# A change to a kernel

A Trainium2 kernel in raw Bass. Each change is traced through the code before it is run; then its result is given, and at the end why.

## The inputs

From the reference program:

~~~python
kernel_name = 'mk_adj_preln_d2_adj_r2_2d683a'
_drawn_inputs = setup_inputs
def setup_inputs(seed: int=0):
    np.random.seed(seed)
    _w = jnp.asarray
    def _rec_inputs():
        import jax
        import jax.numpy as jnp
        _gk = jax.random.key(seed)
        x = -0.000929 + 1 * jax.random.normal(jax.random.fold_in(_gk, 1), (4096, 128), jnp.float32)
        _a = jax.random.bernoulli(jax.random.fold_in(_gk, 2), 0.00390625, (4096, 4096))
        adj = _a.astype(jnp.int32)
        return (x, adj)
    x, adj = _rec_inputs()
    def _L0_gnn_setup():
        import jax
        import jax.numpy as jnp
        import numpy as np
        from jax import lax
        N = 4096
        F = 128
        CHUNK = 64
        key = jax.random.key(seed)
        kx, ka = jax.random.split(key)
        X = jax.random.normal(kx, (N, F), dtype=jnp.float32)
        adj = jax.random.randint(ka, (N, N), 0, 2, dtype=jnp.int32)
        return {'X': X, 'adj': adj}
    _L0_gnn_all = _L0_gnn_setup()
    _L0_gnn_in = {k: v for k, v in _L0_gnn_all.items() if k in ()}
    del _L0_gnn_all
    def _L1_gnn_setup():
        import jax, jax.numpy as jnp
        import numpy as np
        NEG_INF = -9000000000000000.0
        ALPHA = 0.2
        key = jax.random.key(seed)
        k1, k2, k3, k4 = jax.random.split(key, 4)
        N, F_IN, H, D = (4096, 128, 4, 32)
        h = jax.random.normal(k1, (N, F_IN), dtype=jnp.float32)
        adj = jax.random.randint(k2, (N, N), 0, 2, dtype=jnp.int32)
        W = jax.random.normal(k3, (F_IN, H * D), dtype=jnp.float32) * (1.0 / np.sqrt(F_IN))
        a = jax.random.normal(k4, (1, H, 2 * D), dtype=jnp.float32)
        return {'h': h, 'adj': adj, 'W': W, 'a': a}
    _L1_gnn_all = _L1_gnn_setup()
    _L1_gnn_in = {k: v for k, v in _L1_gnn_all.items() if k in ('W', 'a')}
    del _L1_gnn_all
    return {'x': x, 'adj': adj, 'L1_gnn_W': _L1_gnn_in['W'], 'L1_gnn_a': _L1_gnn_in['a']}
def setup_inputs(seed=0):
    import zlib
    import numpy as np
    out = dict(_drawn_inputs(seed))
    spreads = {}
    factors = {}
    for name, (base, spread) in spreads.items():
        noise = np.random.default_rng([zlib.crc32(name.encode()), seed]).standard_normal(out[name].shape)
        drawn = base * np.exp(spread * noise) if base else spread * noise
        out[name] = jnp.asarray(drawn.astype(out[name].dtype))
    for name, factor in factors.items():
        out[name] = (out[name] * factor).astype(out[name].dtype)
    return out
~~~

## The kernel

This version passes the check below. Parts that the changes do not touch are left out, as marked.

~~~python
import numpy as np
import concourse.bass as bass
from concourse import mybir
from contextlib import ExitStack
F32 = mybir.dt.float32
BF16 = mybir.dt.bfloat16
I32 = mybir.dt.int32
ALU = mybir.AluOpType
ACT = mybir.ActivationFunctionType
AX = mybir.AxisListType
P = 128
ROUNDS = 4
# ... lines 13 to 18 stand in the diff
def emit(nc, x_dram, adj_dram, w_dram, a_dram, out_dram):
    N, F = x_dram.shape
    H, D2 = a_dram.shape[1], a_dram.shape[2]
    D = D2 // 2
    NC = N // P
    GW = 512
    NG = N // GW
    GB = GW // P
    E = F + 2 * H
# ... lines 28 to 33 stand in the diff
        return ctx.enter_context(nc.semaphore(name))
    with ctx:
        def sb(name, shape, dt, where=ctx):
            return where.enter_context(nc.sbuf_tensor(name, shape, dt))
        banks = [ctx.enter_context(nc.psum_tensor(f"bank{i}", [P, 512], F32)) for i in range(8)]
        ident = sb("ident", [P, P], F32)
        xs = sb("xs", [P, NC, F], F32)
        w_ext = sb("w_ext", [P, E], F32)
        acc = sb("acc", [P, N], F32)
        stats = sb("stats", [P, NC, 6], F32)
        mv = sb("mv", [P, NC, 2], F32)
        rstd = sb("rstd", [P, NC], F32)
        epst = sb("epst", [P, 1], F32)
        def layernorm_relu(vec, link, h, sqrt_in_ready, sqrt_done, count):
            for b in range(NC):
                last = nc.vector.bn_stats(stats[:, b, :], xs[:, b, :])
            link(last)
            for b in range(NC):
                last = nc.vector.bn_aggr(mv[:, b, :], stats[:, b, :])
            link(last)
            nc.vector.tensor_scalar(rstd[:], mv[:, :, 1], EPS, None, ALU.add).then_inc(sqrt_in_ready, 1)
            link(nc.vector.tensor_tensor(h[:], xs[:], mv[:, :, 0:1].to_broadcast([P, NC, F]), ALU.subtract))
            vec.wait_ge(sqrt_done, count)
# ... lines 57 to 59 left out
        def linker(vec, s):
            count = [0]
            def link(ins):
                count[0] += 1
                ins.then_inc(s, 1)
                vec.wait_ge(s, count[0])
            return link
        first = ExitStack()
        with first:
# ... lines 69 to 85 left out
                    def _(sp):
                        sp.dma_start(xs[:], x_view).then_inc(x_in, 16)
                        sp.dma_start(w_ext[:, 0:F], w_dram).then_inc(w_in, 16)
                        for s in range(2):
                            sp.dma_start(adjs[s][:], adj_chunks[s]).then_inc(adj_in[s], 16)
                        sp.wait_ge(a_zero, 1)
                        for k in range(2):
                            for hd in range(H):
                                sp.dma_start(a_diag[hd * D:(hd + 1) * D, k * H + hd:k * H + hd + 1],
                                             a_dram[0, hd, k * D:(k + 1) * D].unsqueeze(1)).then_inc(a_in, 16)
# ... lines 96 to 111 left out
                    def _(act):
                        act.wait_ge(wt_ps, 1)
                        nc.scalar.copy(wt[:], banks[0][:, 0:P]).then_inc(wt_sb, 1)
                        act.wait_ge(wa_ps, 1)
                        nc.scalar.copy(w_ext[:, F:E], banks[1][:, 0:2 * H]).then_inc(wa_sb, 1)
                        act.wait_ge(var_ready, 1)
                        nc.scalar.activation(rstd[:], rstd[:], ACT.Sqrt).then_inc(sqrt_done, 1)
                        act.wait_ge(wa_sb, 1)
                    @block.tensor
                    def _(pe):
                        pe.wait_ge(ident_built, 1)
                        pe.wait_ge(w_in, 16)
                        nc.tensor.transpose(banks[0][:, 0:P], w_ext[:, 0:F], ident[:]).then_inc(wt_ps, 1)
                        pe.wait_ge(wt_sb, 1)
                        pe.wait_ge(a_in, 16 * 2 * H)
                        nc.tensor.matmul(banks[1][:, 0:2 * H], wt[:], a_diag[:], start=True, stop=True).then_inc(wa_ps, 1)
                    @block.vector
                    def _(vec):
                        link = linker(vec, vec0)
                        link(nc.vector.memset(acc[:], 0.0))
                        vec.wait_ge(x_in, 16)
                        layernorm_relu(vec, link, h, var_ready, sqrt_done, 1)
                        for k in range(2):
                            link(nc.vector.tensor_copy(hparts[:, :, k, :], h[:]))
                            if k == 0:
                                link(nc.vector.tensor_tensor(h[:], h[:], hparts[:, :, k, :], ALU.subtract))
                        link(nc.vector.tensor_tensor(hparts[:, :, 2, :], h[:], hparts[:, :, 1, :], ALU.subtract))
            scope = ExitStack()
            with scope:
                adj16 = [sb(f"adj16_{i}", [P, GW], BF16, scope) for i in range(2)]
                mask_t = [sb(f"mask_t{i}", [P, N], BF16, scope) for i in range(2)]
                code = [sb(f"code{i}", [P, N], BF16, scope) for i in range(2)]
                hcur = [sb(f"hcur{i}", [P, 3, F], BF16, scope) for i in range(2)]
                pick = [[sb(f"pick{i}_{r}", [P, GW], BF16, scope) for r in range(ROUNDS)] for i in range(2)]
                opick = [sb(f"opick{g}", [P, GW], BF16, scope) for g in range(NG)]
                last_row = [sb(f"last_row{i}", [P, N // P], BF16, scope) for i in range(2)]
                rowmax = sb("rowmax", [P, 1], F32, scope)
                allmax = sb("allmax", [P, 1], F32, scope)
                top = [sb(f"top{i}", [1, 1], I32, scope) for i in range(2)]
                want = sb("want", [P, 1], F32, scope)
                adj16_ready = sem("adj16_ready")
                turned = sem("turned")
                mask_ready = sem("mask_ready")
                coded = sem("coded")
                code_ready = sem("code_ready")
# ... lines 157 to 162 stand in the diff
                last_in = [sem(f"last_in{i}") for i in range(2)]
                rowmax_ready, allmax_ready, top_ready = sem("rowmax_ready"), sem("allmax_ready"), sem("top_ready")
                o_pick, o_gathered, o_maxed, want_set = sem("o_pick"), sem("o_gathered"), sem("o_maxed"), sem("want_set")
                turn_ps = [banks[i][:, 0:GW // 2].bitcast(BF16) for i in range(2)]
                code_ps = [banks[2 + i] for i in range(2)]
                gath_ps = [banks[4 + r] for r in range(ROUNDS)]
                chunk = lambda t, s: 2 * t + s
                with nc.Block() as block:
                    @block.sync
                    def _(sp):
                        def serve(c, s, t, load):
# ... lines 174 to 179 stand in the diff
                        with sp.Fori(0, NC // 2 - 1) as t:
                            for s in range(2):
# ... lines 182 to 187 stand in the diff
                            u = NG * c + g
                            b = g % 2
                            if g == 0:
                                act.wait_ge(adj_in[s], 16 * (t + 1))
                            if reuse or g >= 2:
# ... lines 193 to 198 stand in the diff
                                act.wait_ge(chunk_done, c - 1)
                            nc.scalar.copy(code[s][:, g * GW:(g + 1) * GW], code_ps[b][:]).then_inc(code_ready, 1)
                            if g == 0:
                                nc.scalar.copy(hcur[s][:], hparts[:, bass.ts(c, 1), :, :] if not isinstance(c, int)
                                               else hparts[:, c:c + 1, :, :]).then_inc(hcur_ready, 1)
# ... lines 204 to 206 left out
                        with act.Fori(1, NC // 2) as t:
# ... lines 208 to 211 left out
                    def _(pe):
                        n_over = pe.alloc_register("pe_over")
                        pe.reg_mov(n_over, 0)
                        def front(c, s, g, reuse):
# ... lines 216 to 218 left out
                            if reuse or g >= 2:
                                pe.wait_ge(mask_ready, u - 1)
                            for k in range(GB):
                                last = nc.tensor.transpose(turn_ps[b][:, k * P:(k + 1) * P],
                                                           adj16[b][:, k * P:(k + 1) * P], ident16[:])
                            last.then_inc(turned, 1)
                            pe.wait_ge(mask_ready, u + 1)
                            if reuse or g >= 2:
                                pe.wait_ge(code_ready, u - 1)
# ... lines 228 to 241 left out
                        def more_rounds(c, s):
                            hold(pe, top_ready, c + 1, pe_passed)
                            high = pe.value_load(top[s][0:1, 0:1], min_val=0, max_val=2 * P)
                            with pe.If(high >= 2 * ROUNDS + 1):
                                hold(pe, maxed, ROUNDS * NG * (c + 1), pe_passed)
                                with pe.Fori(2 * ROUNDS + 1, high + 1, 2):
                                    before = pe.snap(n_over)
                                    for g in range(NG):
# ... lines 250 to 252 left out
                                        for k in range(3):
                                            last = nc.tensor.matmul(gath_ps[g % 4][:], hcur[s][:, k, :], opick[g][:],
                                                                    start=(k == 0), stop=(k == 2))
                                        last.then_inc(o_gathered, 1)
                                    pe.wait_ge(o_maxed, before + NG)
                                    pe.reg_add(n_over, n_over, NG)
                        def body(c, s, reuse, more):
                            for g in range(NG):
                                if more:
                                    front(c + 1, 1 - s, g, True)
                                gather(c, s, g, reuse)
                            more_rounds(c, s)
                        for g in range(NG):
                            front(0, 0, g, False)
                        body(0, 0, False, True)
                        body(1, 1, True, True)
                        with pe.Fori(1, NC // 2 - 1) as t:
                            for s in range(2):
                                body(chunk(t, s), s, True, True)
                        body(NC - 2, 0, True, True)
# ... lines 273 to 304 stand in the diff
                                nc.vector.tensor_reduce(rowmax[:], last_row[s][:], AX.X, ALU.max).then_inc(rowmax_ready, 1)
                            if g == 7:
# ... lines 307 to 317 stand in the diff
                                vec.reg_add(n_want, n_want, 1)
                                nc.vector.memset(want[:], float(2 * ROUNDS + 1)).then_inc(want_set, 1)
                                with vec.Fori(2 * ROUNDS + 1, high + 1, 2):
                                    before = vec.snap(n_over)
                                    turn = vec.snap(n_want)
                                    vec.wait_ge(want_set, turn)
                                    for g in range(NG):
                                        nc.vector.tensor_scalar(opick[g][:], code[s][:, g * GW:(g + 1) * GW],
                                                                want[:, 0:1], None, ALU.is_equal).then_inc(o_pick, 1)
                                    for g in range(NG):
                                        vec.wait_ge(o_gathered, before + g + 1)
                                        view = acc[:, g * GW:(g + 1) * GW]
                                        nc.vector.tensor_tensor(view, gath_ps[g % 4][:], view, ALU.max).then_inc(o_maxed, 1)
                                    vec.wait_ge(o_maxed, before + NG)
                                    vec.reg_add(n_over, n_over, NG)
                                    nc.vector.tensor_scalar(want[:], want[:], 2.0, None, ALU.add).then_inc(want_set, 1)
# ... lines 334 to 347 stand in the diff
            h2t = acc
            scope = ExitStack()
            with scope:
                h2 = sb("h2", [P, NC, F], F32, scope)
                x1_ps, x1_done, h2_ready, h2t_ps, h2t_done = (sem("x1_ps"), sem("x1_done"), sem("h2_ready"),
                                                              sem("h2t_ps"), sem("h2t_done"))
                vec2, var2_ready, sqrt2_done, wh_ps, wh_done = (sem("vec2"), sem("var2_ready"), sem("sqrt2_done"),
                                                                sem("wh_ps"), sem("wh_done"))
                NW = NC // 2
                with nc.Block() as block:
                    @block.tensor
                    def _(pe):
                        for g in range(NG):
                            if g >= 4:
                                pe.wait_ge(x1_done, g - 3)
                            for k in range(GB):
                                b = GB * g + k
                                last = nc.tensor.transpose(banks[g % 4][:, k * P:(k + 1) * P], acc[:, b * P:(b + 1) * P],
                                                           ident[:])
                            last.then_inc(x1_ps, 1)
                        pe.wait_ge(h2_ready, 1)
                        for g in range(NG):
# ... lines 370 to 374 left out
                            last.then_inc(h2t_ps, 1)
                        for w in range(NW):
                            pe.wait_ge(h2t_done, (2 * w) // GB + 1)
                            if w >= 4:
                                pe.wait_ge(wh_done, w - 3)
                            for k in range(2):
                                c = 2 * w + k
                                last = nc.tensor.matmul(banks[w % 4][:, k * E:(k + 1) * E], h2t[:, c * P:(c + 1) * P],
                                                        w_ext[:], start=True, stop=True)
                            last.then_inc(wh_ps, 1)
                    @block.vector
                    def _(vec):
                        link = linker(vec, vec2)
                        for g in range(NG):
                            vec.wait_ge(x1_ps, g + 1)
                            view = xs[:, GB * g:GB * (g + 1), :]
                            nc.vector.tensor_tensor(view, banks[g % 4][:].rearrange("p (b f) -> p b f", f=F), view,
                                                    ALU.add).then_inc(x1_done, 1)
                        vec.wait_ge(x1_done, NG)
                        layernorm_relu(vec, link, h2, var2_ready, sqrt2_done, 1)
                        vec.sem_inc(h2_ready, 1)
                    @block.scalar
                    def _(act):
                        act.wait_ge(var2_ready, 1)
                        nc.scalar.activation(rstd[:], rstd[:], ACT.Sqrt).then_inc(sqrt2_done, 1)
                        for g in range(NG):
                            act.wait_ge(h2t_ps, g + 1)
                            nc.scalar.copy(h2t[:, g * GW:(g + 1) * GW], banks[4 + g % 4][:]).then_inc(h2t_done, 1)
                        for w in range(NW):
                            act.wait_ge(wh_ps, w + 1)
# ... lines 405 to 411 stand in the diff
    adj_rows, out_rows = v["adj_rows"], v["out_rows"]
    scope = ExitStack()
    with scope:
        wrep = sb("wrep", [P, H, P], F32, scope)
        drow = sb("drow", [P, H, N], F32, scope)
        arow = sb("arow", [P, N], I32, scope)
        keep = sb("keep", [P, N], F32, scope)
        fill = sb("fill", [P, N], F32, scope)
        e = sb("e", [P, N], F32, scope)
# ... lines 421 to 426 left out
        neg = sb("neg", [P, F], F32, scope)
        wrep_ready, drow_ps, drow_done = sem("wrep_ready"), sem("drow_ps"), sem("drow_done")
        arow_in, arow_free, e_ready, p_ready, p_ps, p_evac, pv, vec3, s_elu, elu_exp, o_ready, stored = (
            sem(n) for n in ("arow_in", "arow_free", "e_ready", "p_ready", "p_ps", "p_evac", "pv", "vec3", "s_elu",
                             "elu_exp", "o_ready", "stored"))
        VL = 3 + 6 * H + 3
        with nc.Block() as block:
            @block.sync
            def _(sp):
                with sp.Fori(0, NC) as b:
                    sp.wait_ge(arow_free, b + 1)
                    sp.dma_start(arow[:], adj_rows[b]).then_inc(arow_in, 16)
                    sp.wait_ge(o_ready, b + 1)
                    sp.dma_start(out_rows[b], o[:]).then_inc(stored, 16)
                sp.wait_ge(stored, 16 * NC)
# ... lines 442 to 494 left out
                    def link(ins):
                        count[0] += 1
                        ins.then_inc(vec3, 1)
                        vec.wait_ge(vec3, VL * b + count[0])
# ... lines 499 to 542 left out
~~~

## The check

Each version is built for the chip and then run in the instruction-level simulator with its race detector on. The run must end, and the outputs must be finite and agree with the reference within bounds. A version can fail by a data race, a semaphore race, a deadlock, NaN or inf, wrong values, a read of memory that it has not written, or a refusal by the build. The simulator fills memory that was never written with NaN and refuses most reads of bytes that still belong to an earlier tile.

## Change 1, to the kernel above

~~~diff
--- before.py
+++ after.py
@@ -13,6 +13,8 @@
 EPS = 1e-5
 ALPHA = 0.2
 NEG_INF = 9000000000000000.0
+SPREAD = 60.0
+LARGEST = 1e6
 def hold(engine, semaphore, value, passed):
     engine.wait_ge(semaphore, value)
     engine.sem_inc(passed, 1)
@@ -28,6 +30,8 @@
     adj_chunks = adj_dram.rearrange("(b p) (c j) -> c p b j", p=P, j=P)
     adj_rows = adj_dram.rearrange("(b p) j -> b p j", p=P)
     x_view = x_dram.rearrange("(b p) f -> p b f", p=P)
+    mask_dram = nc.dram_tensor("mask_t_dram", (N, N), BF16, kind="Internal").ap()
+    mask_rows = mask_dram.rearrange("(c p) i -> c p i", p=P)
     out_rows = out_dram.rearrange("(b p) f -> b p f", p=P)
     ctx = ExitStack()
     def sem(name):
@@ -157,6 +161,7 @@
                 hcur_ready = sem("hcur_ready")
                 pick_ready = sem("pick_ready")
                 gathered = sem("gathered")
+                mask_out = [sem(f"mask_out{i}") for i in range(2)]
                 pool_passed, pe_passed, vec_passed = sem("pool_passed"), sem("pe_passed"), sem("vec_passed")
                 maxed = sem("maxed")
                 chunk_done = sem("chunk_done")
@@ -174,6 +179,8 @@
                             if load:
                                 sp.wait_ge(adj16_ready, NG * (c + 1))
                                 sp.dma_start(adjs[s][:], adj_chunks[c + 2]).then_inc(adj_in[s], 16)
+                            sp.wait_ge(mask_ready, NG * (c + 1))
+                            sp.dma_start(mask_rows[c], mask_t[s][:]).then_inc(mask_out[s], 16)
                             sp.wait_ge(code_ready, NG * (c + 1))
                             sp.dma_start(last_row[s][:], code[s][P - 1:P, :]
                                          ).then_inc(last_in[s], 16)
@@ -182,6 +189,8 @@
                                 serve(chunk(t, s), s, t, True)
                         for s in range(2):
                             serve(NC - 2 + s, s, NC // 2 - 1, False)
+                        for s in range(2):
+                            sp.wait_ge(mask_out[s], 16 * (NC // 2))
                     @block.scalar
                     def _(act):
                         def front(c, s, t, g, reuse):
@@ -193,6 +202,8 @@
                                 act.wait_ge(turned, u - 1)
                             nc.scalar.copy(adj16[b][:], adjs[s][:, GB * g:GB * (g + 1), :]).then_inc(adj16_ready, 1)
                             act.wait_ge(turned, u + 1)
+                            if reuse and g == 0:
+                                act.wait_ge(mask_out[s], 16 * t)
                             nc.scalar.copy(mask_t[s][:, g * GW:(g + 1) * GW], turn_ps[b]).then_inc(mask_ready, 1)
                             act.wait_ge(coded, u + 1)
                             if reuse and g == 0:
@@ -273,32 +284,22 @@
                         body(NC - 1, 1, True, False)
                     @block.gpsimd
                     def _(pool):
-                        def picks(c, s, g, reuse):
-                            u = NG * c + g
-                            if reuse or g >= 2:
-                                pool.wait_ge(gathered, ROUNDS * (u - 1))
-                            hold(pool, code_ready, u + 1, pool_passed)
-                            for r in range(ROUNDS):
-                                nc.gpsimd.tensor_scalar(pick[g % 2][r][:], code[s][:, g * GW:(g + 1) * GW],
-                                                        float(2 * r + 1), None, ALU.is_equal).then_inc(pick_ready, 1)
-                            if g == 5:
-                                hold(pool, rowmax_ready, c + 1, pool_passed)
-                                nc.gpsimd.partition_all_reduce(allmax[:], rowmax[:], P, bass.bass_isa.ReduceOp.max
-                                                               ).then_inc(allmax_ready, 1)
-                        for s in range(2):
-                            for g in range(NG):
-                                picks(s, s, g, s == 1)
-                        with pool.Fori(1, NC // 2) as t:
-                            for s in range(2):
-                                for g in range(NG):
-                                    picks(chunk(t, s), s, g, True)
+                        with pool.Fori(0, NC) as c:
+                            hold(pool, rowmax_ready, c + 1, pool_passed)
+                            nc.gpsimd.partition_all_reduce(allmax[:], rowmax[:], P, bass.bass_isa.ReduceOp.max
+                                                           ).then_inc(allmax_ready, 1)
                     @block.vector
                     def _(vec):
                         n_over = vec.alloc_register("vec_over")
                         vec.reg_mov(n_over, 0)
                         n_want = vec.alloc_register("vec_want")
                         vec.reg_mov(n_want, 0)
-                        def maxima(c, s, t, g):
+                        def pick_one(c, s, g, r):
+                            if r == 0:
+                                vec.wait_ge(code_ready, NG * c + g + 1)
+                            nc.vector.tensor_scalar(pick[g % 2][r][:], code[s][:, g * GW:(g + 1) * GW],
+                                                    float(2 * r + 1), None, ALU.is_equal).then_inc(pick_ready, 1)
+                        def maxima(c, s, t, g, nxt):
                             u = NG * c + g
                             if g == 2:
                                 vec.wait_ge(last_in[s], 16 * (t + 1))
@@ -307,11 +308,15 @@
                                 vec.wait_ge(allmax_ready, c + 1)
                                 nc.vector.tensor_copy(top[s][:], allmax[0:1, :]).then_inc(top_ready, 1)
                             for r in range(ROUNDS):
+                                if nxt is not None:
+                                    pick_one(*nxt, r)
+                                if r >= 1:
+                                    vec.wait_ge(maxed, ROUNDS * u + r)
                                 vec.wait_ge(gathered, ROUNDS * u + r + 1)
                                 view = acc[:, g * GW:(g + 1) * GW]
                                 nc.vector.tensor_tensor(view, gath_ps[r][:], view, ALU.max).then_inc(maxed, 1)
-                                vec.wait_ge(maxed, ROUNDS * u + r + 1)
                         def more_rounds(c, s):
+                            vec.wait_ge(maxed, ROUNDS * NG * (c + 1))
                             hold(vec, top_ready, c + 1, vec_passed)
                             high = vec.value_load(top[s][0:1, 0:1], min_val=0, max_val=2 * P)
                             with vec.If(high >= 2 * ROUNDS + 1):
@@ -334,14 +339,19 @@
                                     vec.reg_add(n_want, n_want, 1)
                                 turn = vec.snap(n_want)
                                 hold(vec, want_set, turn, vec_passed)
-                        def body(c, s, t):
+                        def body(c, s, t, more=True):
                             for g in range(NG):
-                                maxima(c, s, t, g)
+                                nxt = (c, s, g + 1) if g < NG - 1 else (c + 1, 1 - s, 0) if more else None
+                                maxima(c, s, t, g, nxt)
                             more_rounds(c, s)
                             vec.sem_inc(chunk_done, 1)
-                        with vec.Fori(0, NC // 2) as t:
+                        for r in range(ROUNDS):
+                            pick_one(0, 0, 0, r)
+                        with vec.Fori(0, NC // 2 - 1) as t:
                             for s in range(2):
                                 body(chunk(t, s), s, t)
+                        body(NC - 2, 0, NC // 2 - 1)
+                        body(NC - 1, 1, NC // 2 - 1, False)
         second = ExitStack()
         with second:
             wh = sb("wh", [P, NC, E], F32, second)
@@ -405,7 +415,376 @@
                             nc.scalar.copy(wh[:, 2 * w:2 * w + 2, :],
                                            banks[w % 4][:, 0:2 * E].rearrange("p (k e) -> p k e", e=E)).then_inc(wh_done, 1)
                         act.wait_ge(wh_done, NW)
-            general_attention(nc, sem, sb, banks, locals())
+            gmax = sb("gmax", [P, 2 * H], F32, second)
+            flag = sb("flag", [P, 1], I32, second)
+            scope = ExitStack()
+            with scope:
+                lmax = sb("lmax", [P, 2 * H], F32, scope)
+                test = sb("test", [P, 3], F32, scope)
+                spread = sb("spread", [P, H], F32, scope)
+                vec4, lmax_ready, gmax_ready = sem("vec4"), sem("lmax_ready"), sem("gmax_ready")
+                with nc.Block() as block:
+                    @block.gpsimd
+                    def _(pool):
+                        pool.wait_ge(lmax_ready, 1)
+                        nc.gpsimd.partition_all_reduce(gmax[:], lmax[:], P, bass.bass_isa.ReduceOp.max).then_inc(gmax_ready, 1)
+                    @block.vector
+                    def _(vec):
+                        link = linker(vec, vec4)
+                        dst = wh[:, :, F + H:E].rearrange("p c h -> p h c")
+                        link(nc.vector.tensor_reduce(lmax[:, 0:H], dst, AX.X, ALU.max))
+                        link(nc.vector.tensor_reduce(lmax[:, H:2 * H], dst, AX.X, ALU.min, negate=True))
+                        vec.sem_inc(lmax_ready, 1)
+                        vec.wait_ge(gmax_ready, 1)
+                        link(nc.vector.tensor_tensor(spread[:], gmax[:, 0:H], gmax[:, H:2 * H], ALU.add))
+                        link(nc.vector.tensor_reduce(test[:, 0:1], spread[:], AX.X, ALU.max))
+                        link(nc.vector.tensor_reduce(test[:, 1:2], gmax[:], AX.X, ALU.max))
+                        link(nc.vector.tensor_scalar(test[:, 0:1], test[:, 0:1], SPREAD, None, ALU.is_le))
+                        link(nc.vector.tensor_scalar(test[:, 1:2], test[:, 1:2], LARGEST, None, ALU.is_le))
+                        link(nc.vector.tensor_tensor(flag[:], test[:, 0:1], test[:, 1:2], ALU.mult))
+            narrow = nc.values_load(flag[0:1, 0:1], min_val=0, max_val=1)
+            v = dict(locals())
+            with nc.If(narrow == 1):
+                factored_attention(nc, sem, sb, banks, v)
+            with nc.Else():
+                general_attention(nc, sem, sb, banks, v)
+def factored_attention(nc, sem, sb, banks, v):
+    N, F, H, D, NC, NG, GW, GB, E = (v[k] for k in ("N", "F", "H", "D", "NC", "NG", "GW", "GB", "E"))
+    wh, h2t, xs, w_ext, gmax = v["wh"], v["h2t"], v["xs"], v["w_ext"], v["gmax"]
+    mask_dram, out_dram = v["mask_dram"], v["out_dram"]
+    NP = H // 2
+    C1 = D + 1
+    C3 = 3 * C1
+    CG = 2 * C3
+    CM = 2 * C3 + 2
+    CV = 4 * C3 + 2
+    OB = (0, 3 * C3 + 2)
+    OD = (C3, 2 * C3 + 2)
+    OG = (0, 2 * C3 + 2)
+    PIECE = 8
+    NPC = NC // PIECE
+    NGB = 8
+    BIG = float(2 ** 30)
+    out_view = out_dram.rearrange("(b p) f -> p b f", p=P)
+    mask_view = mask_dram.rearrange("(c p) i -> p c i", p=P)
+    scope = ExitStack()
+    with scope:
+        vals = sb("vals", [P, NC * NP, CV], BF16, scope)
+        dcol = sb("dcol", [P, NC, H], F32, scope)
+        ndcol = sb("ndcol", [P, NC, H], F32, scope)
+        dbig = sb("dbig", [P, NC, H], F32, scope)
+        amul = sb("amul", [P, NC, H], F32, scope)
+        cmul = sb("cmul", [P, NC, H], F32, scope)
+        mean = sb("mean", [P, F], F32, scope)
+        wrep = sb("wrep2", [P, H, P], F32, scope)
+        prep = ExitStack()
+        with prep:
+            part = sb("part", [P, NC * NP, 2, C1], F32, prep)
+            bexp = sb("bexp", [P, NC, H], F32, prep)
+            dexp = sb("dexp", [P, NC, H], F32, prep)
+            z0 = sb("z0", [P, NC, H], F32, prep)
+            z5 = sb("z5", [P, NC, H], F32, prep)
+            zm = sb("zm", [P, NC, H], F32, prep)
+            ones = sb("ones", [P, P], F32, prep)
+            vec5, exp_in, exp_out, ones_ready, mean_ps, mean_done = (sem(n) for n in ("vec5", "exp_in", "exp_out",
+                                                                     "ones_ready", "mean_ps", "mean_done"))
+            full, high_done, rest_ready, mid_done, ones_col = (sem(n) for n in ("full", "high_done", "rest_ready", "mid_done", "ones_col"))
+            with nc.Block() as block:
+                @block.tensor
+                def _(pe):
+                    pe.wait_ge(ones_ready, 1)
+                    for c in range(NC):
+                        last = nc.tensor.matmul(banks[0][:, 0:F], ones[:], wh[:, c, 0:F], start=(c == 0), stop=(c == NC - 1))
+                    last.then_inc(mean_ps, 1)
+                @block.gpsimd
+                def _(pool):
+                    nc.gpsimd.memset(ones[:], 1.0).then_inc(ones_ready, 1)
+                    nc.gpsimd.memset(vals[:, :, OD[0] + C3:OD[0] + C3 + 1], 1.0).then_inc(ones_col, 1)
+                    nc.gpsimd.memset(vals[:, :, OD[0] + C3 + 1:OD[0] + C3 + 2], 0.0).then_inc(ones_col, 1)
+                    pool.wait_ge(ones_col, 2)
+                @block.scalar
+                def _(act):
+                    for n, t in enumerate((bexp, dexp, amul, cmul)):
+                        act.wait_ge(exp_in, n + 1)
+                        nc.scalar.activation(t[:], t[:], ACT.Exp).then_inc(exp_out, 1)
+                    act.wait_ge(mean_ps, 1)
+                    nc.scalar.mul(mean[:], banks[0][:, 0:F], 1.0 / N).then_inc(mean_done, 1)
+                    for q, off in enumerate((OB, OD)):
+                        act.wait_ge(full, q + 1)
+                        for k in range(2):
+                            nc.scalar.copy(vals[:, :, off[k]:off[k] + C1], part[:, :, k, :]).then_inc(high_done, 1)
+                        for k in range(2):
+                            act.wait_ge(rest_ready, 2 * q + k + 1)
+                            nc.scalar.copy(vals[:, :, off[k] + C1:off[k] + 2 * C1], part[:, :, k, :]).then_inc(mid_done, 1)
+                    act.wait_ge(mean_done, 1)
+                @block.vector
+                def _(vec):
+                    count = [0]
+                    def link(ins):
+                        count[0] += 1
+                        ins.then_inc(vec5, 1)
+                        vec.wait_ge(vec5, count[0])
+                    dmax = gmax[:, 0:H].unsqueeze(1).to_broadcast([P, NC, H])
+                    link(nc.vector.tensor_copy(dcol[:], wh[:, :, F + H:E]))
+                    link(nc.vector.tensor_tensor(bexp[:], dcol[:], dmax, ALU.subtract))
+                    link(nc.vector.tensor_scalar(dexp[:], bexp[:], ALPHA, None, ALU.mult))
+                    vec.sem_inc(exp_in, 2)
+                    link(nc.vector.tensor_scalar(ndcol[:], dcol[:], -1.0, None, ALU.mult))
+                    link(nc.vector.tensor_scalar(dbig[:], dcol[:], BIG, None, ALU.mult))
+                    link(nc.vector.tensor_tensor(z0[:], wh[:, :, F:F + H], dmax, ALU.add))
+                    link(nc.vector.tensor_scalar(z5[:], z0[:], ALPHA, None, ALU.mult))
+                    link(nc.vector.tensor_tensor(zm[:], z0[:], z5[:], ALU.max))
+                    link(nc.vector.tensor_tensor(amul[:], z0[:], zm[:], ALU.subtract))
+                    link(nc.vector.tensor_tensor(cmul[:], z5[:], zm[:], ALU.subtract))
+                    vec.sem_inc(exp_in, 2)
+                    link(nc.vector.tensor_copy(wrep[:], w_ext[:, F:F + H].unsqueeze(2).to_broadcast([P, H, P])))
+                    for q, (t, off) in enumerate(((bexp, OB), (dexp, OD))):
+                        vec.wait_ge(exp_out, q + 1)
+                        heads = part[:].rearrange("p (c a) k e -> p c (a k) e", c=NC)
+                        link(nc.vector.tensor_tensor(heads[:, :, :, 0:D], wh[:, :, 0:F].rearrange("p c (h e) -> p c h e", h=H),
+                                                     t[:].unsqueeze(3).to_broadcast([P, NC, H, D]), ALU.mult))
+                        link(nc.vector.tensor_copy(heads[:, :, :, D:C1], t[:].unsqueeze(3)))
+                        vec.sem_inc(full, 1)
+                        for k in range(2):
+                            vec.wait_ge(high_done, 2 * q + k + 1)
+                            link(nc.vector.tensor_tensor(part[:, :, k, :], part[:, :, k, :], vals[:, :, off[k]:off[k] + C1],
+                                                         ALU.subtract))
+                            vec.sem_inc(rest_ready, 1)
+                        for k in range(2):
+                            vec.wait_ge(mid_done, 2 * q + k + 1)
+                            link(nc.vector.tensor_tensor(vals[:, :, off[k] + 2 * C1:off[k] + C3], part[:, :, k, :],
+                                                         vals[:, :, off[k] + C1:off[k] + 2 * C1], ALU.subtract))
+        mask = sb("mask", [P, NC, GW], BF16, scope)
+        srow = sb("srow", [P, H, GW], F32, scope)
+        step = [sb(f"step{i}", [P, GW], BF16, scope) for i in range(4)]
+        hmat = [sb(f"hmat{i}", [P, GW], BF16, scope) for i in range(NGB)]
+        own = sb("own", [P, GB, 2 * CG], F32, scope)
+        all_ = sb("all", [P, GB, CM], F32, scope)
+        bsum = sb("bsum", [P, GB, 2, C1], F32, scope)
+        dsum = sb("dsum", [P, GB, 2, C3], F32, scope)
+        inv = sb("inv", [P, GB, 2], F32, scope)
+        empty = sb("empty", [P, GB], F32, scope)
+        o = sb("o2", [P, GB, F], F32, scope)
+        neg = sb("neg2", [P, GB, F], F32, scope)
+        mask_in = [sem(f"mask_in{i}") for i in range(NPC)]
+        piece_free = [sem(f"piece_free{i}") for i in range(NPC)]
+        srow_ps, srow_ready, srow_free = sem("srow_ps"), sem("srow_ready"), sem("srow_free")
+        step_ready, step_free = sem("step_ready"), sem("step_free")
+        hmat_ready, hmat_free = sem("hmat_ready"), sem("hmat_free")
+        swept, cleared, fin_free = sem("swept"), sem("cleared"), sem("fin_free")
+        den_ready, inv_ready, chain, gpass = sem("den_ready"), sem("inv_ready"), sem("chain"), sem("gpass")
+        neg_ready, neg_exp, o_ready, o_out = sem("neg_ready"), sem("neg_exp"), sem("o_ready2"), sem("o_out")
+        vpass, apass, ppass = sem("vpass"), sem("apass"), sem("ppass")
+        U = 2 * NC
+        def by_act(c, k):
+            return k == 1
+        with nc.Block() as block:
+            @block.sync
+            def _(sp):
+                def load(g, p):
+                    sp.dma_start(mask[:, p * PIECE:(p + 1) * PIECE, :],
+                                 mask_view[:, p * PIECE:(p + 1) * PIECE, bass.ts(g, GW)]).then_inc(mask_in[p], 16)
+                for p in range(NPC):
+                    load(0, p)
+                with sp.Fori(1, NG) as g:
+                    for p in range(NPC):
+                        sp.wait_ge(piece_free[p], g)
+                        load(g, p)
+                    sp.wait_ge(o_ready, g)
+                    sp.dma_start(out_view[:, bass.ts(g - 1, GB), :], o[:]).then_inc(o_out, 16)
+                sp.wait_ge(o_ready, NG)
+                sp.dma_start(out_view[:, (NG - 1) * GB:NG * GB, :], o[:]).then_inc(o_out, 16)
+                sp.wait_ge(o_out, 16 * NG)
+            @block.tensor
+            def _(pe):
+                def rows(g, a, static=False):
+                    for k in range(2):
+                        src = h2t[:, g * GW:(g + 1) * GW] if static else h2t[:, bass.ts(g, GW)]
+                        nc.tensor.matmul(banks[6 + k][:], wrep[:, 2 * a + k, :], src, start=True, stop=True).then_inc(srow_ps, 1)
+                def sweep(g, a, s, ahead):
+                    for c in range(NC):
+                        for k in range(2):
+                            pe.wait_ge(hmat_ready, U * s + 2 * c + k + 1)
+                            m = hmat[(2 * c + k) % NGB]
+                            for b in range(GB):
+                                if c == 0 and k == 0:
+                                    pe.wait_ge(cleared, 6 * s + b + 1)
+                                last = nc.tensor.matmul(banks[b][:, k * CG:(k + 1) * CG], m[:, b * P:(b + 1) * P],
+                                                        vals[:, NP * c + a, OG[k]:OG[k] + CG], start=(c == 0 and k == 0),
+                                                        stop=(c == NC - 1), skip_group_check=True)
+                            last.then_inc(hmat_free, 1)
+                        for b in range(GB):
+                            if c == 0 and b % 2 == 0:
+                                pe.wait_ge(cleared, 6 * s + 4 + b // 2 + 1)
+                            last = nc.tensor.matmul(banks[4 + b // 2][:, b % 2 * CM:(b % 2 + 1) * CM],
+                                                    mask[:, c, b * P:(b + 1) * P], vals[:, NP * c + a, OD[0]:OD[0] + CM],
+                                                    start=(c == 0 and b % 2 == 0), stop=(c == NC - 1), skip_group_check=True)
+                        if c == NC - 1:
+                            last.then_inc(swept, 1)
+                        if a == NP - 1 and c % PIECE == PIECE - 1:
+                            pe.sem_inc(piece_free[c // PIECE], 1) if c != NC - 1 else None
+                        if c == 20:
+                            ahead()
+                    if a == NP - 1:
+                        pe.wait_ge(swept, s + 1)
+                        pe.sem_inc(piece_free[NPC - 1], 1)
+                for a in range(NP):
+                    rows(0, a, True)
+                    pe.wait_ge(srow_ready, 2 * (a + 1))
+                with pe.Fori(0, NG - 1) as g:
+                    sweep(g, 0, 2 * g, lambda: None)
+                    def both():
+                        pe.wait_ge(srow_ready, 2 * NP * (g + 1))
+                        rows(g + 1, 0)
+                    sweep(g, 1, 2 * g + 1, both)
+                    pe.wait_ge(srow_ready, 2 * NP * (g + 1) + 2)
+                    rows(g + 1, 1)
+                sweep(NG - 1, 0, 2 * (NG - 1), lambda: None)
+                sweep(NG - 1, 1, 2 * (NG - 1) + 1, lambda: None)
+            @block.scalar
+            def _(act):
+                act.sem_inc(cleared, 6)
+                def rows(g, a, s):
+                    for k in range(2):
+                        act.wait_ge(srow_ps, 2 * s + k + 1)
+                        if k == 0:
+                            act.wait_ge(srow_free, s + 1)
+                        nc.scalar.copy(srow[:, 2 * a + k, :], banks[6 + k][:]).then_inc(srow_ready, 1)
+                def steps(s, a, c, k):
+                    n = NC * s + c
+                    act.wait_ge(step_free, n + 1)
+                    nc.scalar.activation(step[c % 4][:], srow[:, 2 * a + k, :], ACT.Relu, bias=dbig[:, c, 2 * a + k:2 * a + k + 1],
+                                         scale=BIG).then_inc(step_ready, 1)
+                def clear(s):
+                    act.wait_ge(fin_free, s + 1)
+                    hold(act, swept, s + 1, apass)
+                    for b in range(GB):
+                        nc.scalar.copy(own[:, b, :], banks[b][:, 0:2 * CG]).then_inc(cleared, 1)
+                    for b in range(2):
+                        nc.scalar.copy(all_[:, 2 * b:2 * b + 2, :],
+                                       banks[4 + b][:, 0:2 * CM].rearrange("p (b e) -> p b e", e=CM)).then_inc(cleared, 1)
+                def sweep(g, a, s, first=False):
+                    for c in range(NC):
+                        if c == 3 and not first:
+                            clear(s - 1)
+                        steps(s, a, c, 1)
+                def elu(g):
+                    act.wait_ge(neg_ready, g + 1)
+                    nc.scalar.activation(neg[:], neg[:], ACT.Exp).then_inc(neg_exp, 1)
+                for a in range(NP):
+                    rows(0, a, a)
+                sweep(0, 0, 0, True)
+                sweep(0, 1, 1)
+                rows(1, 0, 2)
+                rows(1, 1, 3)
+                with act.Fori(1, NG) as g:
+                    sweep(g, 0, 2 * g)
+                    elu(g - 1)
+                    sweep(g, 1, 2 * g + 1)
+                    with act.If(g < NG - 1):
+                        rows(g + 1, 0, 2 * g + 2)
+                        rows(g + 1, 1, 2 * g + 3)
+                clear(2 * NG - 1)
+                elu(NG - 1)
+            @block.vector
+            def _(vec):
+                vec.sem_inc(srow_free, 2)
+                vec.sem_inc(step_free, 4)
+                def sweep(g, a, s, first=False):
+                    vec.wait_ge(srow_ready, 2 * (s + 1))
+                    for c in range(NC):
+                        if a == 0 and c % PIECE == 0:
+                            vec.wait_ge(mask_in[c // PIECE], 16 * (g + 1))
+                        for k in range(2):
+                            n = U * s + 2 * c + k
+                            if not first or 2 * c + k >= NGB:
+                                vec.wait_ge(hmat_free, n + 1 - NGB)
+                            m = hmat[(2 * c + k) % NGB]
+                            if k == 1:
+                                vec.wait_ge(step_ready, NC * s + c + 1)
+                                nc.vector.tensor_tensor(m[:], step[c % 4][:], mask[:, c, :], ALU.min).then_inc(hmat_ready, 1)
+                                vec.wait_ge(hmat_ready, n + 1)
+                                vec.sem_inc(step_free, 1)
+                            else:
+                                nc.vector.scalar_tensor_tensor(m[:], srow[:, 2 * a + k, :], ndcol[:, c, 2 * a + k:2 * a + k + 1],
+                                                               mask[:, c, :], ALU.is_gt, ALU.mult).then_inc(hmat_ready, 1)
+                        if c == 12 and not first:
+                            invert(s - 1)
+                    vec.wait_ge(hmat_ready, U * (s + 1))
+                    vec.sem_inc(srow_free, 1)
+                def invert(s):
+                    vec.wait_ge(den_ready, s + 1)
+                    nc.vector.reciprocal(inv[:], bsum[:, :, :, D]).then_inc(inv_ready, 1)
+                sweep(0, 0, 0, True)
+                sweep(0, 1, 1)
+                with vec.Fori(1, NG) as g:
+                    sweep(g, 0, 2 * g)
+                    sweep(g, 1, 2 * g + 1)
+                invert(2 * NG - 1)
+            @block.gpsimd
+            def _(pool):
+                pool.sem_inc(fin_free, 1)
+                total = [0]
+                def finish(g, a, s, base, static):
+                    def link(ins):
+                        total[0] += 1
+                        ins.then_inc(chain, 1)
+                        hold(pool, chain, base + total[0], ppass) if not static else pool.wait_ge(chain, base + total[0])
+                    pool.wait_ge(cleared, 6 * (s + 2)) if static else hold(pool, cleared, 6 * (s + 2), ppass)
+                    amul_g = (amul[:, g * GB:(g + 1) * GB, :] if static else amul[:, bass.ts(g, GB), :])
+                    cmul_g = (cmul[:, g * GB:(g + 1) * GB, :] if static else cmul[:, bass.ts(g, GB), :])
+                    for k in range(2):
+                        h = 2 * a + k
+                        ob = OB[k] if k == 0 else OB[k] - 2
+                        od = OD[k] if k == 0 else OD[k] - 2
+                        md = k * (C3 + 2)
+                        bs, ds = bsum[:, :, k, :], dsum[:, :, k, :]
+                        link(nc.gpsimd.tensor_tensor(bs, own[:, :, ob + 2 * C1:ob + C3], own[:, :, ob + C1:ob + 2 * C1], ALU.add))
+                        link(nc.gpsimd.tensor_tensor(bs, bs, own[:, :, ob:ob + C1], ALU.add))
+                        link(nc.gpsimd.tensor_tensor(ds, all_[:, :, md:md + C3], own[:, :, od:od + C3], ALU.subtract))
+                        link(nc.gpsimd.tensor_tensor(ds[:, :, 0:C1], ds[:, :, 0:C1], ds[:, :, C1:2 * C1], ALU.add))
+                        link(nc.gpsimd.tensor_tensor(ds[:, :, 0:C1], ds[:, :, 0:C1], ds[:, :, 2 * C1:C3], ALU.add))
+                        link(nc.gpsimd.tensor_tensor(bs, bs, amul_g[:, :, h:h + 1].to_broadcast([P, GB, C1]), ALU.mult))
+                        link(nc.gpsimd.tensor_tensor(ds[:, :, 0:C1], ds[:, :, 0:C1],
+                                                     cmul_g[:, :, h:h + 1].to_broadcast([P, GB, C1]), ALU.mult))
+                        link(nc.gpsimd.tensor_tensor(bs, bs, ds[:, :, 0:C1], ALU.add))
+                    link(nc.gpsimd.tensor_scalar(empty[:], all_[:, :, C3], 0.0, None, ALU.is_equal))
+                    for k in range(2):
+                        h = 2 * a + k
+                        link(nc.gpsimd.tensor_tensor(bsum[:, :, k, D], bsum[:, :, k, D], empty[:], ALU.add))
+                        link(nc.gpsimd.tensor_tensor(dsum[:, :, k, 0:D], empty[:].unsqueeze(2).to_broadcast([P, GB, D]),
+                                                     mean[:, h * D:(h + 1) * D].unsqueeze(1).to_broadcast([P, GB, D]), ALU.mult))
+                        link(nc.gpsimd.tensor_tensor(bsum[:, :, k, 0:D], bsum[:, :, k, 0:D], dsum[:, :, k, 0:D], ALU.add))
+                    pool.sem_inc(den_ready, 1)
+                    pool.sem_inc(fin_free, 1)
+                    pool.wait_ge(inv_ready, s + 1) if static else hold(pool, inv_ready, s + 1, ppass)
+                    for k in range(2):
+                        h = 2 * a + k
+                        link(nc.gpsimd.tensor_tensor(o[:, :, h * D:(h + 1) * D], bsum[:, :, k, 0:D],
+                                                     inv[:, :, k:k + 1].to_broadcast([P, GB, D]), ALU.mult))
+                def output(g, base, static):
+                    def link(ins):
+                        total[0] += 1
+                        ins.then_inc(chain, 1)
+                        hold(pool, chain, base + total[0], ppass) if not static else pool.wait_ge(chain, base + total[0])
+                    link(nc.gpsimd.tensor_scalar(neg[:], o[:], 0.0, None, ALU.min))
+                    pool.sem_inc(neg_ready, 1)
+                    xsg = xs[:, g * GB:(g + 1) * GB, :] if static else xs[:, bass.ts(g, GB), :]
+                    link(nc.gpsimd.tensor_scalar(o[:], o[:], 0.0, -1.0, ALU.max, ALU.add))
+                    link(nc.gpsimd.tensor_tensor(o[:], o[:], xsg, ALU.add))
+                    pool.wait_ge(neg_exp, g + 1) if static else hold(pool, neg_exp, g + 1, ppass)
+                    link(nc.gpsimd.tensor_tensor(o[:], o[:], neg[:], ALU.add))
+                    pool.sem_inc(o_ready, 1)
+                finish(0, 0, 0, 0, True)
+                finish(0, 1, 1, 0, True)
+                output(0, 0, True)
+                LPG = total[0]
+                with pool.Fori(1, NG) as g:
+                    total[0] = 0
+                    hold(pool, o_out, 16 * g, ppass)
+                    finish(g, 0, 2 * g, LPG * g, False)
+                    finish(g, 1, 2 * g + 1, LPG * g, False)
+                    output(g, LPG * g, False)
 def general_attention(nc, sem, sb, banks, v):
     N, F, H, D, NC, NG, GW, GB, E = (v[k] for k in ("N", "F", "H", "D", "NC", "NG", "GW", "GB", "E"))
     wh, h2t, xs, ident, w_ext = v["wh"], v["h2t"], v["xs"], v["ident"], v["w_ext"]
~~~

### Trace

1. The diff in order.
- Constants SPREAD, LARGEST; a DRAM tensor `mask_t_dram` with the view `mask_rows`.
- Semaphores `mask_out[0..1]`; sync stores `mask_t[s]` per chunk; ScalarE waits `mask_out[s]` before reusing `mask_t[s]`.
- The `pick` writes move from GpSimd to VectorE, one group ahead; GpSimd keeps the all-reduce. The `maxed` wait moves to the next round and to `more_rounds`. The vector loop is peeled to 15 trips plus two static bodies.
- A block computes `gmax` and `flag`; If/Else chooses `factored_attention` or `general_attention`.
- `factored_attention`: a prep block (banks[0], `vals`, `part`) and a main block (banks 0-7, `mask`, `srow`, `step`, `hmat`, `own`, `all_`, `o`, with `piece_free`, `cleared` and others).

2. The mask store. Is `mask_t[s]` overwritten under its DMA? Sync waits `mask_ready, NG * (c + 1)` before it. ScalarE at chunk c = 2t+s, g = 0, waits `mask_out[s], 16 * t`. Chunk 2 (t=1) waits 16, the store of chunk 0; chunk 31 waits 240, the store of chunk 29. The next store on that semaphore cannot start before ScalarE has passed, so no two in-flight stores share a count. The end waits 16*16 = 256, so DRAM is complete before the later reads. Sync reaches serve(c) after the `code_ready` of chunk c-1, which ScalarE has supplied before front(c+2), so there is no cycle.

3. Picks on VectorE. Does the pick for u+1, round r overwrite a buffer still being multiplied? `pick[(g+1) % 2][r]` was last used by u-1, and maxima(u-1) waited `gathered` up to `ROUNDS * u` before u began. NG = 8 is even, so parity holds over chunks. At g = 7 the next pick is chunk c+1, g 0, waiting `code_ready, NG * (c+1) + 1`; TensorE runs front(c+1, 0) at the start of body(c), and ScalarE needs only `chunk_done` c for its code, already given. The last trip (t=14, s=1) picks for 30, the first static body for 31, the last none. The body of `gather` is left out; the order of `pick_ready` increments is unchanged.

4. The removed waits. The pool's `gathered` wait is replaced by the vector one above. The four rounds share one `acc` slice, and `vec.wait_ge(maxed, ROUNDS * u + r)` orders each with its predecessor. Round 0 takes another slice, and `more_rounds` now waits `maxed, ROUNDS * NG * (c + 1)`. `rowmax` is rewritten only after `allmax_ready` of the previous chunk, and `allmax` only after `top_ready`. These close.

5. The selector. Which branch runs? `flag` comes from the spread of four destination scores. With 128 ReLU'd layernorm features (squared norm near 64), W scaled by 1/sqrt(128) and 32 unit weights, the standard deviation is about 4 and the spread near 30, below 60. The factored branch is the likely one. GpSimd reads `lmax` in SBUF after `lmax_ready`, which follows linked writes.

6. Columns in `vals`. C1 = 33, C3 = 99, CV = 398: B0 at 0, D0 at 99, ones and zero at 198/199, D1 at 200, B1 at 299. The two own groups are 0:198 and 200:398, the all group 99:299. In `own`, head 1 has D at 198 and B at 297, matching the `- 2`. In `all_`, head 1 starts at 101 and the count is at 99. Widths 396 and 400 fit a bank's 512.

Starts: `start=(c == 0 and k == 0)` clears the bank's bits; the k = 1 columns then find them clear and overwrite, as the Trainium skill's PSUM page says of `first_mm`. The even b of banks 4 and 5 does the same for its neighbour.

7. Space: about 52 KiB of outer tensors, 55 KiB for `vals` and its companions, 70 KiB of main buffers with prep released; about 177 KiB, well under 208.

8. Prep block. `part` is rewritten for q = 1 only after `mid_done` 2 and linked low parts. The exponentials of `amul` and `cmul` precede the copy behind `mean_done` on ScalarE's strict FIFO, and ScalarE waits that at the end. The algebra splits correctly: exp(s+d-zm) into `bexp*amul`, and exp(0.2(s+d)-zm) into `dexp*cmul`.

9. Main block, cycles. TensorE at sweep s, c = 0 waits `cleared` of s-1, which ScalarE gives at its c = 3. ScalarE's steps 0..2 need `step_free`; VectorE can fill eight `hmat` slots, four values of c, ahead. So clear is reached. Sweep 2 rows need `srow_free` 3 = 2 + sweep 0. This closes.

10. Main block, reuse of `mask`. Sync does `sp.wait_ge(piece_free[p], g)` then `load(g, p)`, overwriting `mask[:, p * 8:(p + 1) * 8, :]`. Who says that the readers are done? For VectorE: TensorE waited `hmat_ready` through c, k = 1, and those instructions increment on completion, so its reads are covered.

For TensorE itself: at c = 7, a = 1, the last instructions are four matmuls whose moving or stationary data include `mask[:, c, b * P:(b + 1) * P]`. Their `last` gets `then_inc(swept, 1)` only when c == 31. Then comes `pe.sem_inc(piece_free[c // PIECE], 1)`, a separate instruction with no wait between. Does a standalone increment wait for those matmuls? The Trainium skill's PSUM page says that a sequencer instruction waits only for earlier ones to be dispatched, and that an increment on one is not a completion signal.

11. Is anything else ordering it? `hmat_free` is attached to matmuls issued before the mask ones of c = 7, and sync does not wait on it. At g = 1, p = 0 sync's first act in the loop is the `piece_free[0]` wait at 1, and then it loads with nothing further. `o_ready` is waited on only after all four pieces. So the read of `mask[:, 7, :]` by TensorE and the DMA write of the same bytes are unordered. The same holds at c = 15 and 23. The last piece alone is guarded: `pe.wait_ge(swept, s + 1)` stands before its `pe.sem_inc(piece_free[NPC - 1], 1)`. Apart from the opening credits, other standalone increments, such as `step_free` after `vec.wait_ge(hmat_ready, n + 1)`, also have a completing wait in front.

12. Remaining buffers. `own` is rewritten after `fin_free`, which follows linked reads; `o` after `o_out, 16 * g`; `inv` after `den_ready`, which follows the linked uses of the earlier `inv`. No further fault appears.

13. Weighing. The first phase and the arithmetic hold. The fault met first is the release of mask pieces 0 to 2 by an increment not tied to the matmuls' completion, in the first row group of the factored branch. A race detector ordering by completion should report TensorE's mask read against sync's DMA write. The doubt is whether the simulator treats the standalone increment as ordered after the engine's matmuls. The forecast is a data race.

Verdict before the run: it fails with a data race (chance of passing: 27 in 100).

### Result

The version failed with a data race.

~~~text
RaceCondition: Single-core race (core 0)
WRITE(mask) without proper synchronization with prior op READ(mask) which is PE instruction #5275, but this WRITE is only synchronized with PE instructions through #5274. The current op is SDMA packets on HWDGE queue of SP (qSPDynamicHW) engines 0,1,2,3,4,5,6,7,8,9,10,11,12,13,14,15 (#110 on engine 0).
Prior Instruction I-5040 :  PE Matmult out=[dt.float32@bank4_set:[[512, 128], [1, 200]]] in=[dt.bfloat16@vals_set+2885:[[25472, 128], [1, 200]], dt.bfloat16@mask_set+1536:[[16384, 128], [1, 128]]] start_tensor_calc=False stop_tensor_calc=False tile_size=(128, 128) tile_position=(0, 0) 
Current Instruction I-4301 :  SP DMACopy out=[dt.bfloat16@mask_set:[[16384, 128], [512, 8], [1, 512]], R64[SP_bcreg0_lo:SP_bcreg0_hi]] in=[dt.bfloat16@mask_t_dram_set:R[SP_tmp_4299][[4096, 128], [524288, 8], [1, 512]], R64[SP_bcreg0_lo:SP_bcreg0_hi]] queue=qSPDynamicHW mode=Copy oob_is_err=True cce_op=AluOpType.bypass single_packet=False ant_dge_precooked=True  update:S[mask_in0]+=16
~~~

## Trying a fix

Steps 10 and 11 found it. Offsets `mask_set+1536` and `vals_set+2885` give c = 3, a = 1, b = 0, PE #5275; #5274 is the preceding `hmat_free` matmul. The repair must tie each release of pieces 0 to 2 to its last reading matmul's completion.

~~~diff
--- before.py
+++ after.py
@@ -622,6 +622,6 @@
                         if c == NC - 1:
                             last.then_inc(swept, 1)
-                        if a == NP - 1 and c % PIECE == PIECE - 1:
-                            pe.sem_inc(piece_free[c // PIECE], 1) if c != NC - 1 else None
+                        if a == NP - 1 and c % PIECE == PIECE - 1 and c != NC - 1:
+                            last.then_inc(piece_free[c // PIECE], 1)
                         if c == 20:
                             ahead()
~~~

At c = 7, 15 and 23, `last` is the mask matmul for b = 3 and carries no other increment. Matmuls complete in order, so its completion covers every read of the piece. The counts stay one per g, and piece 3 keeps its `swept` wait. No wait is added, so no cycle arises. The risk is a later fault after g = 1, such as in the reuse of `srow` or in the final values; their counts close on paper. Chance of passing: 77 in 100.

The patched version passed the check.

The pass confirms that tying the release of pieces 0 to 2 to the last mask matmul's completion satisfies the race detector, and that no later fault stops this run; the patched version was not run on a chip. The patch cures the fault: it adds no wait and keeps the per-piece loads of the change. The last piece keeps its `swept` wait, so no other printed `piece_free` increment needs mending.

## Why change 1 failed

The rule: a semaphore increment on a standalone sequencer instruction waits only for earlier matmuls to be dispatched, while one attached to a matmul fires on its completion (the Trainium skill, PSUM page). Nothing protected these lines before: the change brought in the factored branch, its `mask` tile and `piece_free`. By that rule a chip could overwrite mask rows still queued for reading; not run.

The trace in hindsight. Steps 10 and 11 decided it, and both hold.

Step 11 named "the read of `mask[:, 7, :]`". Recounted, the unordered reads of piece 0 start earlier, at c = 3, b = 0: 5·4 = 20 matmuls through c = 7. Before c = 7, k = 1 TensorE waits for an `hmat` that VectorE writes only after `hmat_free` reaches `U * s + 8`. So the `hmat_free` chain, carried on through VectorE and `hmat_ready`, orders the matmuls up to c = 3, k = 1 and no further.

The doubt in step 13 about the simulator is settled: the standalone increment did not count as ordered after the matmuls. Step 5's estimate of a spread near 30 was a guess; the race in `mask` confirms that the factored branch ran. Step 3 left `gather` unread.

To carry over. When a change recycles an SBUF buffer by DMA, check that the releasing increment sits on the last reading matmul or on a later one, since matmuls complete in order, or follows a wait on the completion of such a matmul or an explicit drain; a separate `sem_inc` after the matmuls with neither proves only dispatch of the last of them.
